# A change to a kernel

A Trainium2 kernel in raw Bass for eight cores. Each change is traced through the code before it is run; then its result is given, and at the end why.

## The inputs

From the reference program:

~~~python
kernel_name = 'mk_dlrm_tower_d1_rec_r8_fe93c4'
~~~

The reference program's inputs, by name, type and shape, before any split over the cores:

~~~text
dense_ctx: float32 [2048, 16]
ids: int32 [2048, 27]
tbl_0: float32 [1000, 128]
tbl_1: float32 [1250, 128]
tbl_2: float32 [1000, 128]
tbl_3: float32 [1000, 128]
tbl_4: float32 [12500, 128]
tbl_5: float32 [1250, 128]
tbl_6: float32 [1000, 128]
tbl_7: float32 [1000, 128]
tbl_8: float32 [12500, 128]
tbl_9: float32 [125000, 128]
tbl_10: float32 [12500, 128]
tbl_11: float32 [1000, 128]
tbl_12: float32 [1000, 128]
tbl_13: float32 [12500, 128]
tbl_14: float32 [12500, 128]
tbl_15: float32 [12500, 128]
tbl_16: float32 [1250, 128]
tbl_17: float32 [12500, 128]
tbl_18: float32 [1000, 128]
tbl_19: float32 [12500, 128]
tbl_20: float32 [1000, 128]
tbl_21: float32 [1000, 128]
tbl_22: float32 [1000, 128]
tbl_23: float32 [1000, 128]
tbl_24: float32 [12500, 128]
tbl_25: float32 [1000, 128]
tbl_26: float32 [1000, 128]
W_top1: float32 [367, 512]
b_top1: float32 [512]
W_top2: float32 [512, 256]
b_top2: float32 [256]
W_top3: float32 [256, 1]
~~~

## The kernel

This version passes the check below. Lines that stand in the diff are not repeated here, as marked.

~~~python
from contextlib import ExitStack
import numpy as np
import concourse.bass as bass
from concourse import mybir
F32 = mybir.dt.float32
F32R = mybir.dt.float32r
I32 = mybir.dt.int32
ALU = mybir.AluOpType
ACT = mybir.ActivationFunctionType
P = 128
CORES = 8
BATCH = 2048
B = BATCH // CORES
HALVES = B // P
F = 27
D = 128
CTX = 16
H1, H2 = 512, 256
PAIRS = F * (F - 1) // 2
ROWS = 1000
CHUNKS = -(-ROWS // P)
ONE_HOT = (2, 3, 11, 12, 20, 21, 22, 23, 25, 26)
UNIT = 2
HOT_UNITS = len(ONE_HOT) // UNIT
RAW_SLOTS = 4
SPLIT_SLOTS = 4
HOT_SLOTS = 3
ACT_CHUNKS = (0, 2, 2, 1, 2)
GATHERED = tuple(f for f in range(F) if f not in ONE_HOT)
SIZES = (4, 4, 4, 4, 1)
assert sum(SIZES) == len(GATHERED)
ROW_ORDER = [(h, k) for h in range(HALVES) for k in range(len(SIZES))]
# ... lines 33 to 86 stand in the diff
    ctx = ExitStack()
    with ctx:
        def sb(name, shape, dt=F32):
            return ctx.enter_context(nc.sbuf_tensor(name, shape, dt))
        def psum(name, shape):
            return ctx.enter_context(nc.psum_tensor(name, shape, F32))
        def sem(name):
            return ctx.enter_context(nc.semaphore(name))
# ... lines 95 to 101 stand in the diff
        tab_hi = sb("tab_hi", [P, SPLIT_SLOTS, CHUNKS * D], F32R)
        tab_lo = sb("tab_lo", [P, SPLIT_SLOTS, CHUNKS * D], F32R)
        one_hot = sb("one_hot", [P, HOT_SLOTS, CHUNKS, UNIT * B], F32R)
# ... lines 105 to 131 stand in the diff
        gathered = [[sem(f"gathered{h}_{k}") for k in range(len(SIZES))] for h in range(HALVES)]
        stored = sem("stored")
        ident_zero = sem("ident_zero")
        ident_done = sem("ident_done")
        row_done = sem("row_done")
        ones_done = sem("ones_done")
        x_pads_done = sem("x_pads_done")
        z_pads_done = sem("z_pads_done")
        oh_ready = sem("oh_ready")
        oh_act_ready = sem("oh_act_ready")
        distance_done = sem("distance_done")
        minus_row_done = sem("minus_row_done")
# ... lines 144 to 210 stand in the diff
                load_table(i)
                if i + 1 < HOT_UNITS:
                    load_hot_ids(i + 1)
            sp.wait_ge(z_pads_done, 1)
            for q in range(4):
                sp.dma_start(z[32 * q + CTX_ROW:32 * q + CTX_ROW + CTX // 4, 0, :],
# ... lines 217 to 232 stand in the diff
            pool.wait_ge(ident_zero, 1)
            pool.affine_select(out=ident[:, :], in_=ident[:, :], compare_op=ALU.not_equal, fill=1.0,
                               base=0, pattern=[[-1, P]], channel_multiplier=1).then_inc(ident_done, 1)
            pool.iota(row_of[:, :], pattern=[[1, CHUNKS]], base=0, channel_multiplier=CHUNKS,
                      allow_small_or_imprecise_dtypes=True).then_inc(row_done, 1)
            pool.memset(x[:, :, F:FS], 0.0).then_inc(x_pads_done, 1)
            pool.wait_ge(ids_loaded, 16)
            for h, k in ROW_ORDER:
                for f in ROW_UNITS[k]:
                    pool.indirect_dma_start(
                        out=rows[:, h, GATHERED.index(f), :], out_offset=None, in_=tables[f][:, :],
                        in_offset=bass.IndirectOffsetOnAxis(ap=ids_sb[:, h, f:f + 1], axis=0),
# ... lines 245 to 254 stand in the diff
                    dve.wait_ge(hot_done, UNIT * (u - HOT_SLOTS + 1))
# ... lines 256 to 302 stand in the diff
            act.activation(minus_row[:, :], row_of[:, :], ACT.Copy, scale=-1.0).then_inc(minus_row_done, 1)
            def compare(u):
                act.wait_ge(minus_row_done, 1)
                act.wait_ge(hot_ids_loaded[u], 16)
                if u >= HOT_SLOTS:
                    act.wait_ge(hot_done, UNIT * (u - HOT_SLOTS + 1))
                chunks = range(CHUNKS - ACT_CHUNKS[u], CHUNKS)
                for c in chunks:
                    act.activation(one_hot[:, u % HOT_SLOTS, c, :], hot_ids_sb[:, u, :], ACT.Abs,
                                   bias=minus_row[:, c:c + 1]).then_inc(distance_done, 1)
                for n, c in enumerate(chunks):
# ... lines 314 to 335 stand in the diff
                         banks[:, X_BANKS[at % len(X_BANKS)], 0:len(unit) * ns].rearrange("p (f b) -> p b f", b=ns)
                         ).then_inc(x_out, 1)
            def copy_hot(u):
                act.wait_ge(hot_done, UNIT * (u + 1))
                copy_x(ONE_HOT[UNIT * u:UNIT * u + UNIT], 0, B, FILLS.index(("hot", u)))
            def copy_rows(h, k):
# ... lines 342 to 361 stand in the diff
                at = FILLS.index(fill)
                if at >= len(X_BANKS):
                    pe.wait_ge(x_out, at - len(X_BANKS) + 1)
                return banks[:, X_BANKS[at % len(X_BANKS)], :]
            def hot_unit(u):
                dst = bank_free(("hot", u))
                whole = u < WHOLE_UNITS
                for i in range(UNIT):
                    table = UNIT * u + i
                    slot = (table - WHOLE) % SPLIT_SLOTS
                    if whole:
                        pe.wait_ge(raw_loaded[table], 16)
                        parts = [raw[:, table, :]]
                    else:
                        pe.wait_ge(tab_lo_done, table - WHOLE + 1)
                        parts = [tab_hi[:, slot, :], tab_lo[:, slot, :]]
                    for c in range(CHUNKS):
                        if i == 0:
                            own = CHUNKS - ACT_CHUNKS[u]
                            if c < own:
                                pe.wait_ge(oh_ready, CHUNKS * u - sum(ACT_CHUNKS[:u]) + c + 1)
                            else:
                                pe.wait_ge(oh_act_ready, sum(ACT_CHUNKS[:u]) + c - own + 1)
                        hot = one_hot[:, u % HOT_SLOTS, c, i * B:(i + 1) * B]
                        if whole:
                            hot = hot.bitcast(F32)
                        for n, part in enumerate(parts):
                            last = pe.matmul(dst[:, i * B:(i + 1) * B], part[:, c * D:(c + 1) * D], hot,
                                             start=(c == n == 0), stop=(c == CHUNKS - 1 and n == len(parts) - 1))
                    last.then_inc(hot_done, 1)
            def row_unit(h, k):
                dst = bank_free(("row", h, k))
                pe.wait_ge(gathered[h][k], 16 * len(ROW_UNITS[k]))
# ... lines 395 to 483 stand in the diff
    return at.reshape(P, J)
def kernel(**inputs):
    import concourse.bacc as bacc
    from concourse.bass_utils import run_bass_kernel_spmd as run
    nc = bacc.Bacc("TRN2", target_bir_lowering=False, num_devices=CORES)
    arrays = [{} for _ in range(CORES)]
    def given(name, of_core):
        for core in range(CORES):
            arrays[core]["in_" + name] = of_core[core]
        a = of_core[0]
        return nc.dram_tensor("in_" + name, a.shape, mybir.dt.from_np(a.dtype), kind="ExternalInput").ap()
    def repeated(name, a):
        return given(name, [np.ascontiguousarray(a)] * CORES)
    def split(name, a, axis, shape):
        return given(name, [np.ascontiguousarray(part).reshape(shape) for part in np.split(a, CORES, axis)])
    ids = np.asarray(inputs["ids"])
    w1 = np.asarray(inputs["W_top1"])
    b1 = np.asarray(inputs["b_top1"])
    joined = np.concatenate([w1, np.zeros((1, H1), w1.dtype), b1[None]])
    hot = [np.asarray(inputs[f"tbl_{f}"]) for f in ONE_HOT]
    pad = np.zeros((P * CHUNKS - ROWS, D), hot[0].dtype)
    hot_tables = np.stack([np.concatenate([t, pad]).reshape(P, CHUNKS * D) for t in hot])
    args = [split("ids", ids, 0, (B, F)),
            split("hot_ids", ids.T[list(ONE_HOT)], 1, (HOT_UNITS, UNIT * B)),
            split("ctx_t", np.asarray(inputs["dense_ctx"]).T, 1, (CTX, B)),
            {f: repeated(f"tbl_{f}", inputs[f"tbl_{f}"]) for f in GATHERED},
            repeated("hot_tables", hot_tables), repeated("w1z", joined[w1_rows()]),
            repeated("W_top2", inputs["W_top2"]), repeated("b_top2", inputs["b_top2"]),
            repeated("W_top3", inputs["W_top3"])]
    out = nc.dram_tensor("out_0", (B, 1), F32, kind="ExternalOutput").ap()
    build(nc, *args, out)
    r = run(nc, arrays, core_ids=list(range(CORES)))
    return np.concatenate([r.results[core]["out_0"] for core in range(CORES)])
~~~

## The check

Each version is built for the chip and then run in the instruction-level simulator with its race detector on. The run must end, and the outputs must be finite and agree with the reference within bounds. A version can fail by a data race, a semaphore race, a deadlock, NaN or inf, wrong values, a read of memory that it has not written, or a refusal by the build. The simulator fills memory that was never written with NaN and refuses most reads of bytes that still belong to an earlier tile.

## Change 1, to the kernel above

~~~diff
--- before.py
+++ after.py
@@ -33,54 +33,30 @@
 ROW_UNITS = [GATHERED[sum(SIZES[:k]):sum(SIZES[:k + 1])] for k in range(len(SIZES))]
 COLUMNS = ONE_HOT + GATHERED
 FS = 32
-J = 4
-PAINT = [[(0, F, 1), (1, F, 2), (2, F, 6), (3, F, 0)],
-         [(0, 20, 4), (1, 24, 5), (2, 12, 2), (3, 16, 3)],
-         [(0, 4, 0), (1, 8, 1)]]
+J = 7
+MOVING = 4 * J
 CTX_ROW = F
 BIAS_SLOT = (3, FS - 1, 0)
 GROUPS_BANK = 4
 BANKS = 8
-BATCH_BANKS = [(range(5, 8), range(0, 2), range(5, 8)), (range(0, 2), range(2, 5), range(5, 8))]
-X_BANKS = (2, 3, 4)
-L1_BANK = (0, 5)
-TURN_BANKS = ((1, 2), (6, 7))
-L2_BANK = (3, 4)
-BATCHES = [(h, b) for h in range(HALVES) for b in range(len(BATCH_BANKS[h]))]
-assert all(4 * GROUPS_BANK * sum(map(len, banks)) == P for banks in BATCH_BANKS)
-ACT_SAMPLES = [(0, 1), (0, 1)]
-DVE_SAMPLES = [(2, 3), (2, 3)]
-Z_PARTS = (slice(0, 1), slice(1, J))
-TURNS = len(TURN_BANKS[0])
+BATCH_BANKS = (range(2, 5), range(5, 8), range(2, 4))
+X_BANKS = (0, 1)
+L1_BANK = 5
+TURN_BANKS = (6, 7)
+L2_BANK = 4
+Y_BANK = 0
+assert 4 * GROUPS_BANK * sum(map(len, BATCH_BANKS)) == P
+COPIES = 8
+ACT_SAMPLES = (0, 1)
+DVE_SAMPLES = (2, 3)
+TURNS = len(TURN_BANKS)
 TURN = H1 // TURNS
 WHOLE_UNITS = 1
 WHOLE = WHOLE_UNITS * UNIT
 assert WHOLE <= RAW_SLOTS
-W1_PART = CHUNKS * D // H1
-W1_PARTS = J // W1_PART
-W1_RAW = len(ONE_HOT)
-W2_RAW = W1_RAW + W1_PARTS
-assert H1 // P * H2 == CHUNKS * D
-PE_ORDER = [("hot", 0), ("hot", 1), ("row", 0, 0), ("hot", 2), ("row", 0, 1), ("row", 0, 2), ("hot", 3),
-    ("row", 0, 3), ("hot", 4), ("row", 0, 4), ("row", 1, 0), ("row", 1, 1), ("gram", 0, 0),
-    ("gram", 0, 1), ("row", 1, 2), ("gram", 0, 2), ("row", 1, 3), ("row", 1, 4),
-    ("gram", 1, 0), ("gram", 1, 1), ("gram", 1, 2), ("l1", 0), ("l1lo", 0),
-    ("bias", 0), ("bias", 1), ("l1", 1), ("turn", 0, 0), ("turn", 0, 1), ("l1lo", 1), ("l2", 0, 0),
-    ("turn", 1, 0), ("turn", 1, 1), ("l2", 0, 1), ("l2lo", 0), ("l2", 1, 0), ("l2", 1, 1), ("l2lo", 1)]
-ACT_ORDER = [("compare", 1), ("compare", 2), ("hi", 2), ("hi", 3), ("hot", 0), ("compare", 3),
-    ("hi", 4), ("hi", 5), ("hot", 1), ("hi", 6), ("row", 0, 0), ("hi", 7), ("hot", 2), ("row", 0, 1), ("hi", 8),
-    ("row", 0, 2), ("hi", 9), ("compare", 4), ("hot", 3), ("row", 0, 3), ("w1hi", 0),
-    ("w1hi", 1), ("hot", 4), ("row", 0, 4), ("row", 1, 0), ("w2hi",), ("b2hi",), ("row", 1, 1), ("z", 0, 0),
-    ("z", 0, 1), ("row", 1, 2), ("row", 1, 3), ("row", 1, 4), ("z", 0, 2),
-    ("z", 1, 0), ("z", 1, 1), ("z", 1, 2), ("relu", 0, 0), ("relu", 0, 1), ("h1hi", 0, 0), ("h1hi", 0, 1),
-    ("relu", 1, 0), ("relu", 1, 1), ("h1hi", 1, 0), ("h1hi", 1, 1)]
-DVE_ORDER = [("compare", 0, range(8)), ("compare", 1, range(6)), ("compare", 2, range(6)), ("lo", 2), ("lo", 3),
-    ("compare", 3, range(5)), ("lo", 4), ("compare", 3, range(5, 7)), ("lo", 5), ("lo", 6), ("lo", 7),
-    ("compare", 4, range(6)), ("lo", 8), ("lo", 9), ("w1lo", 0), ("w1lo", 1),
-    ("w2lo",), ("b2lo",), ("z", 0, 0), ("z", 0, 1), ("z", 0, 2), ("zsplit", 0), ("z", 1, 0), ("z", 1, 1),
-    ("z", 1, 2), ("zsplit", 1), ("h1lo", 0, 0), ("h1lo", 0, 1), ("h1lo", 1, 0), ("h1lo", 1, 1),
-    ("l3", 0), ("l3", 1)]
-FILLS = [s for s in PE_ORDER if s[0] in ("hot", "row")]
+FILLS = (("hot", 0), ("hot", 1), ("row", 0, 0), ("hot", 2), ("row", 0, 1), ("row", 0, 2), ("hot", 3),
+         ("row", 0, 3), ("hot", 4), ("row", 0, 4), ("row", 1, 0), ("row", 1, 1), ("row", 1, 2), ("row", 1, 3),
+         ("row", 1, 4))
 def fills_of(h):
     return 1 + max(i for i, s in enumerate(FILLS) if s[0] == "hot" or s[1] <= h)
 def build(nc, ids, hot_ids, ctx_t, tables, hot_tables, w1z, w2, b2, w3, out):
@@ -95,7 +71,7 @@
         ident = sb("ident", [P, P])
         row_of = sb("row_of", [P, CHUNKS])
         minus_row = sb("minus_row", [P, CHUNKS])
-        ones = sb("ones", [1, P], F32R)
+        ones = sb("ones", [1, P])
         ids_sb = sb("ids_sb", [P, HALVES, F], I32)
         hot_ids_sb = sb("hot_ids_sb", [P, HOT_UNITS, UNIT * B], I32)
         raw = sb("raw", [P, RAW_SLOTS, CHUNKS * D])
@@ -105,27 +81,25 @@
         rows = sb("rows", [P, HALVES, len(GATHERED), D])
         x = sb("x", [P, B, FS])
         z = sb("z", [P, J, B])
-        z_hi = sb("z_hi", [P, J, B], F32R)
-        z_lo = sb("z_lo", [P, J, B], F32R)
-        w1_hi = sb("w1_hi", [P, J, H1], F32R)
-        w1_lo = sb("w1_lo", [P, J, H1], F32R)
-        w2_hi = sb("w2_hi", [P, H1 // P, H2], F32R)
-        w2_lo = sb("w2_lo", [P, H1 // P, H2], F32R)
-        b2_hi = sb("b2_hi", [1, H2], F32R)
-        b2_lo = sb("b2_lo", [1, H2], F32R)
+        w1 = sb("w1", [P, J, H1])
+        w2_sb = sb("w2_sb", [P, H1 // P, H2])
+        b2_sb = sb("b2_sb", [1, H2])
         w3_sb = sb("w3_sb", [P, H2])
         h1 = sb("h1", [P, HALVES, H1])
-        b2_sb = h1[0:1, HALVES - 1, 0:H2]
-        h1_hi = sb("h1_hi", [P, HALVES, H1 // P, P], F32R)
-        h1_lo = sb("h1_lo", [P, HALVES, H1 // P, P], F32R)
+        h1_t = sb("h1_t", [P, HALVES, H1 // P, P])
+        h2 = sb("h2", [P, H2])
         y = sb("y", [P, HALVES])
+        y_t = sb("y_t", [HALVES, P])
         banks = psum("banks", [P, BANKS, 512])
-        l1_ps = [banks[:, bank, 0:H1] for bank in L1_BANK]
-        l2_ps = [banks[:, bank, 0:H2] for bank in L2_BANK]
-        turn_ps = [[banks[:, bank, 0:TURN] for bank in turns] for turns in TURN_BANKS]
+        l1_ps = banks[:, L1_BANK, 0:H1]
+        l2_ps = banks[:, L2_BANK, 0:H2]
+        turn_ps = [banks[:, bank, 0:TURN] for bank in TURN_BANKS]
+        y_ps = banks[0:HALVES, Y_BANK, 0:P]
         ids_loaded = sem("ids_loaded")
         hot_ids_loaded = [sem(f"hot_ids_loaded{u}") for u in range(HOT_UNITS)]
         raw_loaded = [sem(f"raw_loaded{i}") for i in range(RAW_SLOTS)]
+        w1_loaded = sem("w1_loaded")
+        w2_loaded = sem("w2_loaded")
         b2_loaded = sem("b2_loaded")
         w3_loaded = sem("w3_loaded")
         ctx_loaded = sem("ctx_loaded")
@@ -144,67 +118,51 @@
         hot_done = sem("hot_done")
         tab_hi_done = sem("tab_hi_done")
         tab_lo_done = sem("tab_lo_done")
-        w1_hi_done = sem("w1_hi_done")
-        w1_lo_done = sem("w1_lo_done")
-        w2_hi_done = sem("w2_hi_done")
-        w2_lo_done = sem("w2_lo_done")
-        b2_hi_done = sem("b2_hi_done")
-        b2_lo_done = sem("b2_lo_done")
         transposed = sem("transposed")
         x_out = sem("x_out")
         gram_ready = sem("gram_ready")
-        z_act = [sem(f"z_act{h}") for h in range(HALVES)]
-        z_dve = [sem(f"z_dve{h}") for h in range(HALVES)]
-        z_hi_done = sem("z_hi_done")
-        z_lo_done = sem("z_lo_done")
+        z_act = sem("z_act")
+        z_dve = sem("z_dve")
         l1_ready = sem("l1_ready")
-        relu_done = sem("relu_done")
+        relu_done = [sem(f"relu_done{t}") for t in range(TURNS)]
         turned = sem("turned")
-        h1_hi_done = sem("h1_hi_done")
-        h1_lo_done = sem("h1_lo_done")
+        h1_t_done = [sem(f"h1_t_done{t}") for t in range(TURNS)]
         l2_ready = sem("l2_ready")
         y_done = sem("y_done")
+        y_turned = sem("y_turned")
+        y_t_done = sem("y_t_done")
         def half(h):
             return slice(h * P, (h + 1) * P)
-        def raw_weights(i, columns):
-            return raw[:, i % RAW_SLOTS, :].rearrange("p (a n) -> p a n", n=columns)
         def first_sample(h, b):
-            return h * P + 4 * GROUPS_BANK * sum(map(len, BATCH_BANKS[h][:b]))
+            return h * P + 4 * GROUPS_BANK * sum(map(len, BATCH_BANKS[:b]))
         def copy_pairs(engine, copy, h, b, samples, signal):
-            at, own = BATCHES.index((h, b)), BATCH_BANKS[h][b]
+            own = BATCH_BANKS[b]
             s0, ns = first_sample(h, b), 4 * GROUPS_BANK * len(own)
-            src = banks[:, own[0]:own[-1] + 1, 0:GROUPS_BANK * 4 * F].rearrange("p a (g s m) -> p a g s m",
-                                                                              g=GROUPS_BANK, s=4)
+            src = banks[:, own[0]:own[-1] + 1, 0:GROUPS_BANK * 4 * MOVING].rearrange(
+                "p a (g s m) -> p a g s m", g=GROUPS_BANK, s=4)
             dst = z[:, :, s0:s0 + ns].rearrange("p j (a g s) -> p a g s j", g=GROUPS_BANK, s=4)
-            engine.wait_ge(gram_ready, at + 1)
-            steps = len(PAINT) * len(samples)
-            for layer, rects in enumerate(PAINT):
-                for n, s in enumerate(samples):
-                    if layer:
-                        engine.wait_ge(signal[h], steps * b + (layer - 1) * len(samples) + n + 1)
-                    for q, nr, group in rects:
-                        c, nj = group * J, min(J, F - group * J)
-                        last = copy(dst[32 * q:32 * q + nr, :, :, s, 0:nj], src[32 * s:32 * s + nr, :, :, s, c:c + nj])
-                    last.then_inc(signal[h], 1)
+            engine.wait_ge(gram_ready, len(BATCH_BANKS) * h + b + 1)
+            for s in samples:
+                for q in range(4):
+                    last = copy(dst[32 * q:32 * q + F, :, :, s, :],
+                                src[32 * s:32 * s + F, :, :, s, q * J:(q + 1) * J])
+            last.then_inc(signal, 1)
         def wait_copied(engine, h, b):
-            engine.wait_ge(z_act[h], len(PAINT) * len(ACT_SAMPLES[h]) * (b + 1))
-            engine.wait_ge(z_dve[h], len(PAINT) * len(DVE_SAMPLES[h]) * (b + 1))
+            engine.wait_ge(z_act, len(BATCH_BANKS) * h + b + 1)
+            engine.wait_ge(z_dve, len(BATCH_BANKS) * h + b + 1)
         block = ctx.enter_context(nc.Block())
         @block.sync
         def _(sp):
             def load_hot_ids(u):
                 sp.dma_start(hot_ids_sb[:, u, :],
                              hot_ids[u:u + 1, :].to_broadcast([P, UNIT * B])).then_inc(hot_ids_loaded[u], 16)
-            def load_raw(i, values):
+            def load_table(i):
                 before = i - RAW_SLOTS
                 if 0 <= before < WHOLE:
                     sp.wait_ge(hot_done, before + 1)
                 elif before >= 0:
                     sp.wait_ge(tab_lo_done, before - WHOLE + 1)
-                sp.dma_start(raw[:, i % RAW_SLOTS, :].rearrange("p (a n) -> p a n", n=values.shape[-1]),
-                             values).then_inc(raw_loaded[i % RAW_SLOTS], 16)
-            def load_table(i):
-                load_raw(i, hot_tables[i, :, :].unsqueeze(1))
+                sp.dma_start(raw[:, i % RAW_SLOTS, :], hot_tables[i, :, :]).then_inc(raw_loaded[i % RAW_SLOTS], 16)
             sp.dma_start(ids_sb[:, :, :], ids.rearrange("(h p) f -> p h f", p=P)).then_inc(ids_loaded, 16)
             load_hot_ids(0)
             for i in range(RAW_SLOTS):
@@ -217,16 +175,13 @@
                              ctx_t[q * CTX // 4:(q + 1) * CTX // 4, :]).then_inc(ctx_loaded, 16)
             for i in range(RAW_SLOTS, len(ONE_HOT)):
                 load_table(i)
-            for n in range(W1_PARTS):
-                load_raw(W1_RAW + n, w1z[:, n * W1_PART:(n + 1) * W1_PART, :])
-            load_raw(W2_RAW, w2.rearrange("(k p) n -> p k n", p=P))
-            sp.dma_start(b2_sb, b2.unsqueeze(0)).then_inc(b2_loaded, 16)
+            sp.dma_start(w1[:, :, :], w1z).then_inc(w1_loaded, 16)
+            sp.dma_start(b2_sb[:, :], b2.unsqueeze(0)).then_inc(b2_loaded, 16)
+            sp.dma_start(w2_sb[:, :, :], w2.rearrange("(k p) n -> p k n", p=P)).then_inc(w2_loaded, 16)
             sp.dma_start(w3_sb[:, :], w3.rearrange("k o -> o k").to_broadcast([P, H2])).then_inc(w3_loaded, 16)
-            for h in range(HALVES):
-                sp.wait_ge(y_done, h + 1)
-                with nc.allow_non_contiguous_dma(reason="one result a partition"):
-                    sp.dma_start(out[half(h), :], y[:, h:h + 1]).then_inc(stored, 16)
-            sp.wait_ge(stored, 16 * HALVES)
+            sp.wait_ge(y_t_done, 1)
+            sp.dma_start(out.rearrange("(h p) o -> h (p o)", p=P), y_t[:, :]).then_inc(stored, 16)
+            sp.wait_ge(stored, 16)
         @block.gpsimd
         def _(pool):
             pool.memset(ident[:, :], 0.0).then_inc(ident_zero, 1)
@@ -245,10 +200,6 @@
                     ).then_inc(gathered[h][k], 16)
         @block.vector
         def _(dve):
-            dve.memset(z[:, :, :], 1.0).then_inc(z_pads_done, 1)
-            dve.wait_ge(z_pads_done, 1)
-            dve.tensor_copy(ones[:, :], z[0:1, 0, 0:P]).then_inc(ones_done, 1)
-            dve.wait_ge(row_done, 1)
             def compare(u, chunks):
                 dve.wait_ge(hot_ids_loaded[u], 16)
                 if u >= HOT_SLOTS:
@@ -256,47 +207,59 @@
                 for c in chunks:
                     dve.tensor_scalar(one_hot[:, u % HOT_SLOTS, c, :], hot_ids_sb[:, u, :],
                                       row_of[:, c:c + 1], None, ALU.is_equal).then_inc(oh_ready, 1)
-            def low_part(lo, whole, hi):
-                return dve.tensor_tensor(lo, whole, hi.bitcast(F32), ALU.subtract)
             def split_table(i):
                 dve.wait_ge(tab_hi_done, i - WHOLE + 1)
                 slot = (i - WHOLE) % SPLIT_SLOTS
-                low_part(tab_lo[:, slot, :], raw[:, i % RAW_SLOTS, :], tab_hi[:, slot, :]).then_inc(tab_lo_done, 1)
-            def split_w1(n):
-                dve.wait_ge(w1_hi_done, n + 1)
-                part = slice(n * W1_PART, (n + 1) * W1_PART)
-                low_part(w1_lo[:, part, :], raw_weights(W1_RAW + n, H1), w1_hi[:, part, :]).then_inc(w1_lo_done, 1)
-            def split_w2():
-                dve.wait_ge(w2_hi_done, 1)
-                low_part(w2_lo[:, :, :], raw_weights(W2_RAW, H2), w2_hi[:, :, :]).then_inc(w2_lo_done, 1)
-            def split_b2():
-                dve.wait_ge(b2_hi_done, 1)
-                low_part(b2_lo[:, :], b2_sb, b2_hi[:, :]).then_inc(b2_lo_done, 1)
+                dve.tensor_tensor(tab_lo[:, slot, :], raw[:, i % RAW_SLOTS, :], tab_hi[:, slot, :].bitcast(F32),
+                                  ALU.subtract).then_inc(tab_lo_done, 1)
             def copy_z(h, b):
-                copy_pairs(dve, dve.tensor_copy, h, b, DVE_SAMPLES[h], z_dve)
-            def split_z(h):
-                wait_copied(dve, h, len(BATCH_BANKS[h]) - 1)
-                dve.wait_ge(ctx_loaded, 16 * 4)
-                for part in Z_PARTS:
-                    dve.tensor_copy(z_hi[:, part, half(h)], z[:, part, half(h)]).then_inc(z_hi_done, 1)
-                dve.wait_ge(z_hi_done, len(Z_PARTS) * (h + 1))
-                dve.tensor_tensor(z_lo[:, :, half(h)], z[:, :, half(h)], z_hi[:, :, half(h)].bitcast(F32),
-                                  ALU.subtract).then_inc(z_lo_done, 1)
-            def split_h1(h, t):
-                dve.wait_ge(h1_hi_done, TURNS * h + t + 1)
-                k = slice(t * TURN // P, (t + 1) * TURN // P)
-                dve.tensor_tensor(h1_lo[:, h, k, :], turn_ps[h][t].rearrange("p (k b) -> p k b", b=P),
-                                  h1_hi[:, h, k, :].bitcast(F32), ALU.subtract).then_inc(h1_lo_done, 1)
+                copy_pairs(dve, dve.tensor_copy, h, b, DVE_SAMPLES, z_dve)
+            def relu_h1(h):
+                dve.wait_ge(l1_ready, h + 1)
+                dve.tensor_scalar_max(h1[:, h, TURN:H1], l1_ps[:, TURN:H1], 0.0).then_inc(relu_done[1], 1)
+            def copy_h1_t(h):
+                dve.wait_ge(turned, TURNS * h + 2)
+                dve.tensor_copy(h1_t[:, h, TURN // P:H1 // P, :],
+                                turn_ps[1].rearrange("p (k b) -> p k b", b=P)).then_inc(h1_t_done[1], 1)
             def layer3(h):
-                if h == 0:
-                    dve.wait_ge(w3_loaded, 16)
+                dve.wait_ge(w3_loaded, 16)
+                if h:
+                    dve.wait_ge(y_done, h)
                 dve.wait_ge(l2_ready, h + 1)
-                dve.scalar_tensor_tensor(h1[:, h, 0:H2], l2_ps[h], 0.0, w3_sb[:, :], ALU.max, ALU.mult,
+                dve.scalar_tensor_tensor(h2[:, :], l2_ps, 0.0, w3_sb[:, :], ALU.max, ALU.mult,
                                          accum_out=y[:, h:h + 1]).then_inc(y_done, 1)
-            steps = {"compare": compare, "lo": split_table, "w1lo": split_w1, "w2lo": split_w2, "b2lo": split_b2, "z": copy_z,
-                     "zsplit": split_z, "h1lo": split_h1, "l3": layer3}
-            for kind, *at in DVE_ORDER:
-                steps[kind](*at)
+            dve.memset(ones[:, :], 1.0).then_inc(ones_done, 1)
+            dve.memset(z[:, :, :], 1.0).then_inc(z_pads_done, 1)
+            dve.wait_ge(row_done, 1)
+            compare(0, range(8))
+            compare(1, range(6))
+            compare(2, range(6))
+            split_table(2)
+            split_table(3)
+            compare(3, range(5))
+            split_table(4)
+            compare(3, range(5, 7))
+            split_table(5)
+            split_table(6)
+            split_table(7)
+            compare(4, range(6))
+            split_table(8)
+            split_table(9)
+            dve.wait_ge(z_pads_done, 1)
+            copy_z(0, 0)
+            copy_z(0, 1)
+            copy_z(0, 2)
+            relu_h1(0)
+            copy_h1_t(0)
+            layer3(0)
+            copy_z(1, 0)
+            copy_z(1, 1)
+            copy_z(1, 2)
+            relu_h1(1)
+            copy_h1_t(1)
+            layer3(1)
+            dve.wait_ge(y_turned, 1)
+            dve.tensor_copy(y_t[:, :], y_ps).then_inc(y_t_done, 1)
         @block.scalar
         def _(act):
             act.wait_ge(row_done, 1)
@@ -314,22 +277,11 @@
                     act.wait_ge(distance_done, sum(ACT_CHUNKS[:u]) + n + 1)
                     at = one_hot[:, u % HOT_SLOTS, c, :]
                     act.activation(at, at.bitcast(F32), ACT.Relu, bias=1.0, scale=-1.0).then_inc(oh_act_ready, 1)
-            def wait_raw(i):
+            def split_table(i):
                 act.wait_ge(raw_loaded[i % RAW_SLOTS], 16 * (i // RAW_SLOTS + 1))
-            def split_table(i):
-                wait_raw(i)
                 if i - WHOLE >= SPLIT_SLOTS:
                     act.wait_ge(hot_done, i - SPLIT_SLOTS + 1)
                 act.copy(tab_hi[:, (i - WHOLE) % SPLIT_SLOTS, :], raw[:, i % RAW_SLOTS, :]).then_inc(tab_hi_done, 1)
-            def split_w1(n):
-                wait_raw(W1_RAW + n)
-                act.copy(w1_hi[:, n * W1_PART:(n + 1) * W1_PART, :], raw_weights(W1_RAW + n, H1)).then_inc(w1_hi_done, 1)
-            def split_w2():
-                wait_raw(W2_RAW)
-                act.copy(w2_hi[:, :, :], raw_weights(W2_RAW, H2)).then_inc(w2_hi_done, 1)
-            def split_b2():
-                act.wait_ge(b2_loaded, 16)
-                act.copy(b2_hi[:, :], b2_sb).then_inc(b2_hi_done, 1)
             def copy_x(unit, s0, ns, at):
                 c = COLUMNS.index(unit[0])
                 act.copy(x[:, s0:s0 + ns, c:c + len(unit)],
@@ -342,20 +294,52 @@
                 act.wait_ge(transposed, ROW_ORDER.index((h, k)) + 1)
                 copy_x(ROW_UNITS[k], h * P, P, FILLS.index(("row", h, k)))
             def copy_z(h, b):
-                copy_pairs(act, act.copy, h, b, ACT_SAMPLES[h], z_act)
-            def relu_h1(h, t):
+                copy_pairs(act, act.copy, h, b, ACT_SAMPLES, z_act)
+            def relu_h1(h):
                 act.wait_ge(l1_ready, h + 1)
-                part = slice(t * TURN, (t + 1) * TURN)
-                act.activation(h1[:, h, part], l1_ps[h][:, part], ACT.Relu).then_inc(relu_done, 1)
-            def split_h1(h, t):
-                act.wait_ge(turned, TURNS * h + t + 1)
-                k = slice(t * TURN // P, (t + 1) * TURN // P)
-                act.copy(h1_hi[:, h, k, :],
-                         turn_ps[h][t].rearrange("p (k b) -> p k b", b=P)).then_inc(h1_hi_done, 1)
-            steps = {"compare": compare, "hi": split_table, "w1hi": split_w1, "w2hi": split_w2, "b2hi": split_b2, "hot": copy_hot, "row": copy_rows,
-                     "z": copy_z, "relu": relu_h1, "h1hi": split_h1}
-            for kind, *at in ACT_ORDER:
-                steps[kind](*at)
+                act.activation(h1[:, h, 0:TURN], l1_ps[:, 0:TURN], ACT.Relu).then_inc(relu_done[0], 1)
+            def copy_h1_t(h):
+                act.wait_ge(turned, TURNS * h + 1)
+                act.copy(h1_t[:, h, 0:TURN // P, :],
+                         turn_ps[0].rearrange("p (k b) -> p k b", b=P)).then_inc(h1_t_done[0], 1)
+            compare(1)
+            compare(2)
+            split_table(2)
+            split_table(3)
+            copy_hot(0)
+            compare(3)
+            split_table(4)
+            split_table(5)
+            copy_hot(1)
+            split_table(6)
+            copy_rows(0, 0)
+            split_table(7)
+            copy_hot(2)
+            copy_rows(0, 1)
+            split_table(8)
+            copy_rows(0, 2)
+            split_table(9)
+            compare(4)
+            copy_hot(3)
+            copy_rows(0, 3)
+            copy_hot(4)
+            copy_rows(0, 4)
+            copy_rows(1, 0)
+            copy_rows(1, 1)
+            act.wait_ge(z_pads_done, 1)
+            copy_z(0, 0)
+            copy_z(0, 1)
+            copy_rows(1, 2)
+            copy_z(0, 2)
+            copy_rows(1, 3)
+            relu_h1(0)
+            copy_h1_t(0)
+            copy_rows(1, 4)
+            copy_z(1, 0)
+            copy_z(1, 1)
+            copy_z(1, 2)
+            relu_h1(1)
+            copy_h1_t(1)
         @block.tensor
         def _(pe):
             def bank_free(fill):
@@ -395,89 +379,92 @@
                 for i, f in enumerate(ROW_UNITS[k]):
                     last = pe.transpose(dst[:, i * P:(i + 1) * P], rows[:, h, GATHERED.index(f), :], ident[:, :])
                 last.then_inc(transposed, 1)
-            def samples(s0, features):
-                return x[:, s0:s0 + 4, features]
             def gram(h, b):
-                if (h, b) == (0, 0):
-                    pe.wait_ge(x_pads_done, 1)
                 pe.wait_ge(x_out, fills_of(h))
-                before = [batch for batch in BATCHES[:BATCHES.index((h, b))]
-                          if {*BATCH_BANKS[batch[0]][batch[1]]} & {*BATCH_BANKS[h][b]}]
-                if before:
-                    wait_copied(pe, *before[-1])
                 s0 = first_sample(h, b)
-                for bank in BATCH_BANKS[h][b]:
+                for bank in BATCH_BANKS[b]:
                     for g in range(GROUPS_BANK):
-                        last = pe.matmul(banks[:, bank, g * 4 * F:(g + 1) * 4 * F],
-                                         samples(s0, slice(0, FS)).rearrange("p b f -> p (b f)"),
-                                         samples(s0, slice(0, F)), start=True, stop=True)
+                        last = pe.matmul(banks[:, bank, g * 4 * MOVING:(g + 1) * 4 * MOVING],
+                                         x[:, s0:s0 + 4, :].rearrange("p b f -> p (b f)"),
+                                         x[:, s0:s0 + 4, 0:MOVING], start=True, stop=True)
                         s0 += 4
                 last.then_inc(gram_ready, 1)
             def layer1(h):
                 if h == 0:
-                    pe.wait_ge(w1_lo_done, W1_PARTS)
-                wait_copied(pe, 1, 2 * h)
-                for n, part in enumerate(Z_PARTS):
-                    pe.wait_ge(z_hi_done, len(Z_PARTS) * h + n + 1)
-                    for j in range(part.start, part.stop):
-                        pe.matmul(l1_ps[h], z_hi[:, j, half(h)], w1_hi[:, j, :], start=(j == 0), stop=False)
-                        pe.matmul(l1_ps[h], z_hi[:, j, half(h)], w1_lo[:, j, :], start=False, stop=False)
-            def layer1_low(h):
-                pe.wait_ge(z_lo_done, h + 1)
+                    pe.wait_ge(w1_loaded, 16)
+                    pe.wait_ge(ctx_loaded, 16 * 4)
+                wait_copied(pe, h, 2)
                 for j in range(J):
-                    last = pe.matmul(l1_ps[h], z_lo[:, j, half(h)], w1_hi[:, j, :], start=False, stop=(j == J - 1))
+                    last = pe.matmul(l1_ps, z[:, j, half(h)], w1[:, j, :], start=(j == 0), stop=(j == J - 1))
                 last.then_inc(l1_ready, 1)
             def turn_h1(h, t):
-                wait_copied(pe, 1, h + 1)
-                pe.wait_ge(relu_done, TURNS * h + t + 1)
+                pe.wait_ge(relu_done[t], h + 1)
                 for k in range(TURN // P):
-                    last = pe.transpose(turn_ps[h][t][:, k * P:(k + 1) * P],
+                    last = pe.transpose(turn_ps[t][:, k * P:(k + 1) * P],
                                         h1[:, h, t * TURN + k * P:t * TURN + (k + 1) * P], ident[:, :])
                 last.then_inc(turned, 1)
             def bias2(h):
                 if h == 0:
                     pe.wait_ge(ones_done, 1)
-                    pe.wait_ge(b2_lo_done, 1)
-                wait_copied(pe, 1, 1)
-                pe.matmul(l2_ps[h], ones[:, :], b2_hi[:, :], start=True, stop=False)
-                pe.matmul(l2_ps[h], ones[:, :], b2_lo[:, :], start=False, stop=False)
-            def layer2(h, t):
-                if (h, t) == (0, 0):
-                    pe.wait_ge(w2_lo_done, 1)
-                pe.wait_ge(h1_hi_done, TURNS * h + t + 1)
-                for k in range(t * TURN // P, (t + 1) * TURN // P):
-                    pe.matmul(l2_ps[h], h1_hi[:, h, k, :], w2_hi[:, k, :], start=False, stop=False)
-                    pe.matmul(l2_ps[h], h1_hi[:, h, k, :], w2_lo[:, k, :], start=False, stop=False)
-            def layer2_low(h):
+                    pe.wait_ge(b2_loaded, 16)
+                pe.matmul(l2_ps, ones[:, :], b2_sb[:, :], start=True, stop=False)
+            def layer2(h):
+                if h == 0:
+                    pe.wait_ge(w2_loaded, 16)
                 for t in range(TURNS):
-                    pe.wait_ge(h1_lo_done, TURNS * h + t + 1)
+                    pe.wait_ge(h1_t_done[t], h + 1)
                     for k in range(t * TURN // P, (t + 1) * TURN // P):
-                        last = pe.matmul(l2_ps[h], h1_lo[:, h, k, :], w2_hi[:, k, :], start=False, stop=(k == H1 // P - 1))
+                        last = pe.matmul(l2_ps, h1_t[:, h, k, :], w2_sb[:, k, :], start=False, stop=(k == H1 // P - 1))
                 last.then_inc(l2_ready, 1)
             pe.wait_ge(ident_done, 1)
             for _ in range(11):
                 pe.matmul(banks[:, 0, 0:P], ident[:, :], ident[:, :], start=True, stop=True)
-            steps = {"hot": hot_unit, "row": row_unit, "gram": gram, "l1": layer1, "l1lo": layer1_low,
-                     "turn": turn_h1, "bias": bias2, "l2": layer2, "l2lo": layer2_low}
-            for kind, *at in PE_ORDER:
-                steps[kind](*at)
+            hot_unit(0)
+            hot_unit(1)
+            row_unit(0, 0)
+            hot_unit(2)
+            row_unit(0, 1)
+            row_unit(0, 2)
+            hot_unit(3)
+            row_unit(0, 3)
+            hot_unit(4)
+            row_unit(0, 4)
+            row_unit(1, 0)
+            row_unit(1, 1)
+            pe.wait_ge(x_pads_done, 1)
+            gram(0, 0)
+            gram(0, 1)
+            row_unit(1, 2)
+            wait_copied(pe, 0, 0)
+            gram(0, 2)
+            row_unit(1, 3)
+            layer1(0)
+            bias2(0)
+            turn_h1(0, 0)
+            turn_h1(0, 1)
+            row_unit(1, 4)
+            layer2(0)
+            pe.wait_ge(y_done, 1)
+            gram(1, 0)
+            gram(1, 1)
+            wait_copied(pe, 1, 0)
+            gram(1, 2)
+            layer1(1)
+            bias2(1)
+            turn_h1(1, 0)
+            turn_h1(1, 1)
+            layer2(1)
+            pe.wait_ge(y_done, 2)
+            pe.matmul(y_ps, y[:, :], ident[:, :], start=True, stop=True).then_inc(y_turned, 1)
 def w1_rows():
     unused, bias = PAIRS + CTX, PAIRS + CTX + 1
     at = np.full((4, FS, J), unused)
-    taken = set()
-    def take(q, n, j, m):
-        a, b = sorted((COLUMNS[n], COLUMNS[m]))
-        if n != m and (a, b) not in taken:
-            taken.add((a, b))
-            at[q, n, j] = a * F - a * (a + 1) // 2 + b - a - 1
-    group_of = np.zeros((4, F), int)
-    for layer in PAINT:
-        for q, nr, group in layer:
-            group_of[q, :nr] = group
     for q in range(4):
-        for n in range(F):
-            for m in range(group_of[q, n] * J, min((group_of[q, n] + 1) * J, F)):
-                take(q, n, m % J, m)
+        for j in range(J):
+            m = q * J + j
+            for n in range(m + 1, F):
+                a, b = sorted((COLUMNS[m], COLUMNS[n]))
+                at[q, n, j] = a * F - a * (a + 1) // 2 + b - a - 1
         at[q, CTX_ROW:CTX_ROW + CTX // 4, 0] = PAIRS + np.arange(q * CTX // 4, (q + 1) * CTX // 4)
     at[BIAS_SLOT] = bias
     assert sorted(at[at != unused]) == [*range(unused), bias]
~~~

### Trace

1. Hunks in the diff's order.
- Constants: J 4 to 7, MOVING = 28, no PAINT. Banks become BATCH_BANKS (2-4, 5-7, 2-3), X_BANKS (0,1), L1 5, turns 6 and 7, L2 4, Y 0. Order tables go, FILLS is literal.
- Buffers: `ones` becomes F32; the hi/lo splits of z, w1, w2, b2, h1 go; `w1`, `w2_sb`, `b2_sb`, `h1_t`, `h2`, `y_t` come.
- Semaphores: `z_act`/`z_dve` become single counters, `relu_done` and `h1_t_done` lists per turn; `y_turned`, `y_t_done`, `w1_loaded`, `w2_loaded` new.
- `copy_pairs`: 8 copies, one increment.
- sync: direct weight loads, one store from `y_t`.
- vector: `relu_h1` and `copy_h1_t` on the second half; straight-line order.
- scalar: first halves; straight-line order.
- tensor: fp32 layers, new waits, final matmul of `y`.
- `w1_rows`: triangular layout.

2. Layout. `for n in range(m + 1, F)` with m = 7q + j: m = 0 takes n = 1..26, m = 13 (q=1, j=6) takes 14..26, m = 27 takes none, so `COLUMNS[27]` is never indexed. Every unordered pair appears once, 351 in all. Context rows are at n = 27..30, j = 0, and bias at (3,31,0). The final assertion holds. z receives gram[n, 7q+j] at partition 32q+n, j, matching `at[q, n, j]`. Unused cells hold finite products or 1.0 and multiply the zero row 367.

3. Does `x[:, s0:s0 + 4, 0:MOVING]` read unwritten column 27? `pool.memset(x[:, :, F:FS], 0.0)` fills 27..31 and `pe.wait_ge(x_pads_done, 1)` precedes gram(0,0). The operand is 4 x 28 = 112 columns; four groups take 448 of a bank's 512. The stationary side is 4 x 32 = 128. Closed.

4. `copy_pairs`, batch (0,0): ns = 48, a = 3, g = 4. Source `32*s` to +27, destination `32*q` to +27, columns 7q..7q+6. ACT has s = 0,1, DVE s = 2,3, so they read quadrants 0,1 and 2,3. The Trainium skill's PSUM page lets different quadrants of one bank be used together. Destinations differ by s. The z rows of `ctx_loaded` are 27..30, disjoint. Both engines wait for `z_pads_done`. Batch (0,2): a = 2, s0 = 96, ns = 32, ending at 128. Eight copies finish in FIFO order before the increment on `last`.

5. x fills with two banks. `x_out` must follow FILLS. ACT's sequence hot0, hot1, row00, hot2, row01, row02, hot3, row03, hot4, row04, row10, row11, row12, row13, row14 is the same list, as is PE's. At index 2 PE waits for x_out 1; at 8 for 7; at 14 for 13. Could PE and ACT lock? For hot2 (index 3) x_out 2 is needed: ACT gives it in copy_hot(1), before `split_table(6)`, which needs hot_done 3 from unit 1. `split_table(8)` needs hot_done 5 from hot2, already issued by then. `split_table(9)` needs 6, also hot2. Hot3 (index 6) needs x_out 5, given by copy_rows(0,1) before `split_table(8)`. Hot4 needs 7, the copy of hot3, placed before. DVE compares 8, 6, 6, 5+2, 6 chunks against ACT's 0, 2, 2, 1, 2: eight each. No cycle.

6. PE middle, first half. gram(0,0) and (0,1) wait for x_out 10 and fill 2-4 and 5-7. row12 (index 12) needs 11, done before ACT's copy_z(0,0). `wait_copied(pe, 0, 0)` needs both counters at 1 before gram(0,2) overwrites 2,3. row13 needs 12, row11. layer1(0) waits for 3 and 3, after ACT's copy_z(0,2), so bank 5 is drained, as are bank 4 for bias and 6,7 for turns. ACT then does row13 and relu(0); turns wait for relu_done[0] and [1]. ACT's copy_h1_t(0) precedes copy_rows(1,4). layer2 waits for both `h1_t_done`. The bias `start=True` stays valid in bank 4, since intervening writes go to 6, 7 and 0.

7. Second half. `pe.wait_ge(y_done, 1)` frees bank 4 before gram(1,0). Banks 2,3 were drained by count 3. Bank 5 was drained by both relu waits, 6 and 7 by the h1_t waits. gram(1,0) needs x_out 15, from copy_rows(1,4), which precedes ACT's copy_z(1,0). Counts 4, 5, 6 match `3*h + b + 1`. DVE issues layer3(0) before copy_z(1,0), while PE has issued layer2(0): no cycle.

8. Relu on bank 5. ACT: `act.activation(h1[:, h, 0:TURN], l1_ps[:, 0:TURN], ...)`; DVE: `dve.tensor_scalar_max(h1[:, h, TURN:H1], l1_ps[:, TURN:H1], 0.0)`. Both wait only for `l1_ready >= h + 1`, and both span all four quadrants. Are they a conflict? The Trainium skill's PSUM page says ScalarE and VectorE reads of one bank and quadrant collide on the chip even at disjoint columns. Nothing orders these two. In the run judged here both are reads, at columns 0..255 and 256..511, with `h1` writes disjoint; no bytes depend on their order, and layer1's writes precede both. A byte-based race detector has nothing to report; a detector that models read against read by bank would. The printed lines cannot decide which, so this stays open as a risk.

9. Turns: ACT reads bank 6, DVE bank 7, PE writes 7 while ACT reads 6. Separate banks. `turned` counts 1, 2, 3, 4 in PE order. Closed by `turn_ps[0]` against `turn_ps[1]`.

10. layer3 and tail. `h2` is rewritten at h = 1 after `dve.wait_ge(y_done, h)`. One input is PSUM, one SBUF. `pe.matmul(y_ps, y[:, :], ident[:, :])` gives 2 x 128 in bank 0 after y_done 2; bank 0's last reader, fill 14, is covered by x_out 15. `y_t` is copied after `y_turned`, stored after `y_t_done`; `out` as h by 128 has the right order.

11. Loads and operands. `w1z` is (128, 7, 512), matching `w1`; PE waits for w1, ctx 64, b2, w2 and `ones_done`. All layer operands are F32 in pairs, N at most 512. The removed `load_raw` calls leave raw slots for tables only, with raw_loaded at 16*(i//4+1). SBUF shrinks: z and weight splits removed exceed the additions. `COPIES` is unused.

12. Weighing. No certain value, coverage, deadlock or build fault was found. The riskiest new access is DVE's read of bank 5 beside ACT's; its values are safe by `l1_ready` and the reuse by both `relu_done` waits, but a bank-conflict report there is the main way to fail, ahead of any other. The forecast is a pass, with a data-race report on bank 5 second.

Verdict before the run: it passes the check (chance of passing: 62 in 100).

### Result

The version failed with a data race.

~~~text
PsumBankConflict: PSUM bank conflict (core 0): Activation READ(banks) and the earlier DVE READ(banks) both use PSUM bank 5, partitions 0-31, and nothing orders them: the earlier instruction is DVE instruction #68 and engine Activation is only synchronized with DVE instructions through #67.
Prior Instruction I-290 : DVE TensorScalarPtr wait:S[l1_ready]>=1 out=[dt.float32@h1_set+256:[[1024, 128], [1, 256]]] in=[dt.float32@banks_set+2816:[[4096, 128], [1, 256]], 0] op0=AluOpType.max reverse0=False op1=AluOpType.bypass reverse1=False apply_transpose=False is_tensor_scalar_addr=False is_scalar_tensor_tensor=False is_tensor_tensor_scan=False negate_second_output=False  update:S[relu_done1]++1
Current Instruction I-445 : ACT Activation wait:S[l1_ready]>=1 out=[dt.float32@h1_set:[[1024, 128], [1, 256]]] in=[dt.float32@banks_set+2560:[[4096, 128], [1, 256]], 0, 1, 0] func=ActivationFunctionType.Relu  update:S[relu_done0]++1
~~~

## Trying a fix

Step 8 names this fault: I-290, DVE's TensorScalarPtr, and I-445, ACT's Relu, both wait only for `l1_ready` >= 1 and read bank 5, partitions 0-31. Both halves need an order; ACT already signals `relu_done[0]`, so DVE can wait for it.

~~~diff
--- before.py
+++ after.py
@@ -217,4 +217,5 @@
             def relu_h1(h):
                 dve.wait_ge(l1_ready, h + 1)
+                dve.wait_ge(relu_done[0], h + 1)
                 dve.tensor_scalar_max(h1[:, h, TURN:H1], l1_ps[:, TURN:H1], 0.0).then_inc(relu_done[1], 1)
             def copy_h1_t(h):
~~~

DVE now reads bank 5 only after ACT's relu of the same half, for both halves. ACT reaches it without needing DVE's relu, so no cycle arises. ACT alone raises `relu_done[0]`, once per half, so the counts 1 and 2 fit. The other shared reads use different quadrants in `copy_pairs` and banks 6 and 7 in the turns. A later fault hidden by this stop is the remaining risk, and a small one. Chance of passing: 90 in 100.

The patched version passed the check.

The run confirms that ordering DVE's read of bank 5 behind ACT's clears the report, and it showed no second fault; the patched version was not run on a chip. The patch cures the fault and keeps the split between the engines. It gives up the overlap of the two relu reads of each half. Placing the halves of `l1_ps` in separate banks would be another place to mend, at the cost of a new bank plan.

## Why change 1 failed

The rule that decides is on the Trainium skill's PSUM page: two engines on one bank and quadrant must be ordered, read against read included. Before the change only ACT drained `l1_ps`, in `relu_h1(h, t)`, so its own queue kept the two parts apart.

A chip would be harmed if the reads overlap in time: that page measured ScalarE read with VectorE read raising `PSUM_COLLISION` and mostly wrong data (this kernel: not run).

The trace in hindsight. Step 8 found the exact pair, bank and missing order, and quoted the skill's rule, then went wrong in the weight it gave them, leaning on "A byte-based race detector has nothing to report". "The printed lines cannot decide which" is true of the detector; but nothing printed supports one that compares bytes only, and the message shows that this one reports read against read by bank. Step 12 then ranked the pass first although step 8 held an unordered pair of reads in every half. Its "its values are safe by `l1_ready`" is false for a chip: that wait orders PE's writes before each read, but it does not keep the two reads apart.

What would have shown it: step 4 cleared `copy_pairs` by different quadrants, and step 9 the turns by separate banks; `relu_h1` has neither protection, and no wait between its readers stood in for them. The patched version supplies that wait.

Steps 6 and 7, which settle the reuse of bank 5, hold on recount: they order PE's writes after both reads, but not one read after the other.

To carry over. When a change splits the draining of one PSUM bank between ScalarE and VectorE, check that the two reads are ordered, in different banks or in different quadrants; disjoint columns do not separate them.
